# A change to a kernel

A Trainium2 kernel in raw Bass. Each change is traced through the code before it is run; then its result is given, and at the end why.

## The inputs

From the reference program:

~~~python
kernel_name = 'mk_conv_seq_d1_conv_nchw512_dae8b6'
_drawn_inputs = setup_inputs
def setup_inputs(seed: int = 0):
    np.random.seed(seed)
    _w = jnp.asarray
    def _rec_inputs():
        import jax
        import jax.numpy as jnp
        _gk = jax.random.key(seed)
        x = 7.22e-05 + 1 * jax.random.normal(jax.random.fold_in(_gk, 1), (16, 512, 32, 32), jnp.float32)
        return x
    x = _rec_inputs()
    def _L0_conv_setup():
        import jax, jax.numpy as jnp
        import numpy as np
        N_HEADS = 8
        key = jax.random.key(seed)
        k1, k2, k3 = jax.random.split(key, 3)
        B, C, H, W = (16, 512, 32, 32)
        x = jax.random.normal(k1, (B, C, H, W), dtype=jnp.float32)
        w_qkv = jax.random.normal(k2, (C, 3 * C), dtype=jnp.float32) * C ** (-0.5)
        b_qkv = jnp.zeros((3 * C,), dtype=jnp.float32)
        w_proj = jax.random.normal(k3, (C, C), dtype=jnp.float32) * C ** (-0.5)
        b_proj = jnp.zeros((C,), dtype=jnp.float32)
        return {'x': x, 'w_qkv': w_qkv, 'b_qkv': b_qkv, 'w_proj': w_proj, 'b_proj': b_proj}
    _L0_conv_all = _L0_conv_setup()
    _L0_conv_in = {k: v for k, v in _L0_conv_all.items() if k in ('w_qkv', 'b_qkv', 'w_proj', 'b_proj', )}
    del _L0_conv_all
    return {
        "x": x,
        "L0_conv_w_qkv": _L0_conv_in["w_qkv"],
        "L0_conv_b_qkv": _L0_conv_in["b_qkv"],
        "L0_conv_w_proj": _L0_conv_in["w_proj"],
        "L0_conv_b_proj": _L0_conv_in["b_proj"],
    }
def setup_inputs(seed=0):
    import zlib
    import numpy as np
    out = dict(_drawn_inputs(seed))
    spreads = {'L0_conv_b_qkv': (0.0, 0.1), 'L0_conv_b_proj': (0.0, 0.1)}
    factors = {}
    for name, (base, spread) in spreads.items():
        noise = np.random.default_rng([zlib.crc32(name.encode()), seed]).standard_normal(out[name].shape)
        drawn = base * np.exp(spread * noise) if base else spread * noise
        out[name] = jnp.asarray(drawn.astype(out[name].dtype))
    for name, factor in factors.items():
        out[name] = (out[name] * factor).astype(out[name].dtype)
    return out
~~~

## The kernel

This version passes the check below. Parts that the changes do not touch are left out, as marked.

~~~python
import concourse.bass as bass
from concourse import mybir
from contextlib import ExitStack
def attention_kernel(nc, x, w_qkv, b_qkv, w_proj, b_proj, out):
    f32, f32r = mybir.dt.float32, mybir.dt.float32r
    ACT = mybir.ActivationFunctionType
    ALU = mybir.AluOpType
    AXX = mybir.AxisListType.X
    P = 128
    BATCH, C, S = x.shape
    HEADS = 8
    D = C // HEADS
    SCALE = float(D) ** -0.5
    KT = C // P
    NH = 2
    HALF = S // NH
    IT = S // P
    UNITS = HEADS * IT
    HALVES = HEADS * NH
    RING = 3
    XRING = 4
    CHUNKS = KT * NH
    MOVES = 5
    TERMS = [(k, i, j) for k in range(KT) for i, j in ((0, 0), (0, 1), (1, 0))]
    NT = len(TERMS)
    GROUP = {0: ("v", 3), 6: ("out", -8), 8: ("out", -7), 14: ("out", -6), 16: ("out", -5),
             22: ("v", 4), 24: ("v", 5), 30: ("v", 6), 32: ("v", 7),
             38: ("out", -4), 40: ("out", -3), 46: ("out", -2), 48: ("out", -1),
             54: ("v", 8), 56: ("v", 9), 62: ("v", 10)}
    for head in range(HEADS):
# ... lines 31 to 37 stand in the diff
    X_SPLIT = {44 + c: c for c in range(CHUNKS)}
    X_LOAD = {c + (40 if c < XRING else 42): c for c in range(CHUNKS)}
    X_POOL = [c for c in range(CHUNKS) if c % KT < 2]
# ... lines 41 to 47 stand in the diff
    def tile_of(t, b, g):
        n, m = g // KT, g % KT
        return t[b, m * P:(m + 1) * P, n * HALF:(n + 1) * HALF]
    def cols(n):
        return slice(n * HALF, (n + 1) * HALF)
    class Body:
        def __init__(self, b, first=False, final=False, drain=False):
            self.b, self.first, self.drain = b, first, drain
            self.before, self.now, self.ahead = not first, not drain, not final and not drain
        def on(self, i, per):
            return self.before if i < 0 else self.now if i < per else self.ahead
        def at(self, per, i):
            return per * self.b + i if per * self.b + i > 0 else None
        def slot(self, unit, e):
            sums = (unit + 2) // 4
            return 2 * unit + e + (max(1, sums) if self.first and unit >= 0 else sums)
        def sum_slot(self, half):
            return 0 if self.drain else self.slot(4 * half + 5, 1) + 1
# ... lines 66 to 72 stand in the diff
    def bodies(body):
        for b in range(BATCH + 1):
            body(Body(b, first=b == 0, final=b == BATCH - 1, drain=b == BATCH))
    ctx = ExitStack()
    with ctx:
        def sb(name, shape, dt=f32):
            return ctx.enter_context(nc.sbuf_tensor(name, shape, dt))
        def sem(name):
            return ctx.enter_context(nc.semaphore(name))
        def dram(name, shape):
            return nc.dram_tensor(name, shape, f32, kind="Internal").ap()
        wq_d = dram("wq_d", [HEADS, P, 2, KT, P])
        wv_d = dram("wv_d", [2, P, 2, KT, 4 * D])
# ... lines 86 to 89 left out
        wv = sb("wv", [P, 2, KT, 4 * D], f32r)
        wp = [sb(f"wp_{s}", [P, KT, C], f32r) for s in "hl"]
        xs = [sb(f"x_{s}", [P, KT, S], f32r) for s in "hl"]
        v_hl = sb("v_hl", [P, IT, 6, P], f32r)
# ... lines 94 to 105 left out
        ring = [sb(f"ring{i}", [P, HALF]) for i in range(XRING)]
        stage = [sb(f"stage{i}", [P, HALF]) for i in range(2)]
        tmp = sb("tmp", [P, NH, HALF])
        rinv = sb("rinv", [P, NH, HALF])
# ... lines 110 to 112 left out
        s64 = [sb(f"s64_{i}", [D, 8]) for i in range(NH)]
        r64 = [sb(f"r64_{i}", [D, 8]) for i in range(NH)]
        nm = sb("nm", [P, IT], f32r)
        bqk = sb("bqk", [P, HEADS])
        bv = sb("bv", [P, KT])
        bp = sb("bp", [P, KT])
        W = 3 * C
# ... lines 120 to 129 stand in the diff
        ps_o = ctx.enter_context(nc.psum_tensor("ps_o", [P, HALF], f32))
# ... lines 131 to 144 stand in the diff
        wv_loaded = sem("wv_loaded")
        x_loaded = [sem(f"x_loaded{i}") for i in range(XRING)]
        x_high = sem("x_high")
        x_low = [sem(f"x_low{i}") for i in range(2)]
        qk_done = sem("qk_done")
        h_done = sem("h_done")
        l_done = sem("l_done")
        moved = [sem(f"moved{i}") for i in range(2)]
        q2_filled = [sem(f"q2_filled{i}") for i in range(NH)]
        s1_done = sem("s1_done")
        max_done = sem("max_done")
        max_stored = [sem(f"max_stored{i}") for i in range(NH)]
        max_loaded = [sem(f"max_loaded{i}") for i in range(NH)]
# ... lines 158 to 164 left out
        s64_loaded = [sem(f"s64_loaded{i}") for i in range(NH)]
        recip_done = sem("recip_done")
        recip_stored = [sem(f"recip_stored{i}") for i in range(NH)]
# ... lines 168 to 172 left out
        v_done = sem("v_done")
        vh_done = sem("vh_done")
        vl_done = sem("vl_done")
        osh_done = sem("osh_done")
        osl_done = sem("osl_done")
        prod_done = sem("prod_done")
# ... lines 179 to 194 stand in the diff
        def half_rows(half):
            at = half // 2 % 2 * D
            return slice(at, at + D), slice(D - at, P - at)
        block = ctx.enter_context(nc.Block())
        @block.sync
        def _(sp):
            def move_head(head):
                i = head % 2
                for dst, src in ((k1[i][0:D, :], qk_h[D:P, :]), (q1[i][0:D, :], qk_h[0:D, :]),
                                 (k1[i][D:P, :], qk_h[D:P, :]), (q1[i][D:P, :], qk_l[0:D, :]),
                                 (k2[i][D:P, :], qk_l[D:P, :])):
                    sp.dma_start(dst.bitcast(f32), src.bitcast(f32)).then_inc(moved[i], 16)
            def fill_q2(head, n):
                sp.dma_start(q2[D:P, cols(n)].bitcast(f32), q1[head % 2][0:D, cols(n)].bitcast(f32)
# ... lines 209 to 212 left out
            def load_max(n):
                sp.dma_start(q2[0:1, cols(n)].bitcast(f32), max_d[n:n + 1, :]).then_inc(max_loaded[n], 16)
            def load_wq(head):
# ... lines 216 to 242 stand in the diff
            for a in range(2):
                sp.dma_start(bv[a * D:(a + 1) * D, :], bvv[a, 2 * D:3 * D, :],
# ... lines 245 to 269 stand in the diff
                    h, u = divmod(U, IT)
                    if u == 0 and B.now:
                        if (v := at(SLOTS, B.slot(U - 1, 1) + 1)) is not None:
                            sp.wait_ge(st_done, v)
                        else:
                            sp.wait_ge(l_done, QK0)
                        if B.on(h + 1, HEADS):
                            move_head(h + 1)
                        fill_q2(h, 1)
                    if u == 2 and B.now:
                        sp.wait_ge(max_done, at(UNITS, 8 * h + 8))
                        store_max(1)
                    if u == 3 and B.now:
                        sp.wait_ge(max_stored[1], at(16 * HEADS, 16 * (h + 1)))
                        load_max(1)
# ... lines 285 to 290 stand in the diff
                    if u == 6 and B.on(h + 1, HEADS):
                        sp.wait_ge(max_done, at(UNITS, 8 * (h + 1) + 4))
                        store_max(0)
                    if u == 7 and B.on(h + 1, HEADS):
                        sp.wait_ge(max_stored[0], at(16 * HEADS, 16 * (h + 2)))
                        load_max(0)
                    if U % 4 == 2 and B.on(half := (U - 6) // 4, HALVES):
                        n, (rows, _) = half % 2, half_rows(half)
# ... lines 299 to 301 left out
                    if U % 4 == 3 and B.on(half := (U - 7) // 4, HALVES):
                        n = half % 2
                        sp.wait_ge(row_stored[n], at(16 * HEADS, 16 * (half // 2 + 1)))
                        sp.dma_start(s64[n][:], sum_d[n].rearrange("(p c) -> p c", p=D)).then_inc(s64_loaded[n], 16)
                    if U % 4 == 1 and B.on(half := (U - 9) // 4, HALVES):
                        n = half % 2
                        sp.wait_ge(recip_done, at(HALVES, half + 1))
                        sp.dma_start(rinv_d[n].rearrange("(p c) -> p c", p=D), r64[n][:]).then_inc(recip_stored[n], 16)
                    if U % 4 == 2 and B.on(half := (U - 10) // 4, HALVES):
                        n = half % 2
                        rows, _ = half_rows(half)
# ... lines 313 to 321 stand in the diff
                    if U in X_LOAD and B.ahead:
                        c = X_LOAD[U]
                        if c >= XRING:
                            i = (c - XRING) % KT // 2
                            sp.wait_ge(x_low[i], at(KT, KT + (c - XRING) // KT * 2 + (c - XRING) % 2 + 1))
                        elif c == 0:
                            sp.wait_ge(x_low[1], at(KT, KT))
                        sp.dma_start(ring[c % XRING][:], x_chunk(b + 1, c)).then_inc(x_loaded[c % XRING], 16)
# ... lines 330 to 340 left out
        def _(pe):
            def product(bank, left, right, terms):
                for e in terms:
                    k, i, j = TERMS[e]
                    mm = nc.tensor.matmul(bank[:], left(i, k), right(j, k), start=e == 0, stop=e == NT - 1)
                return mm
            def project_qk(bank, head, n, terms):
                return product(bank, lambda i, k: wq[head % 2][:, i, k, :],
                               lambda j, k: xs[j][:, k, cols(n)], terms)
            def project_out(bank, g, terms):
# ... lines 351 to 395 stand in the diff
                held = None if B.first else ("out", -9) if B.drain else ("v", 2)
                for U in range(UNITS):
                    h, u = divmod(U, IT)
                    n, i = u // 4, h % 2
                    if B.now:
                        if u % 4 == 0:
                            pe.wait_ge(q2_filled[n], at(16 * HEADS, 16 * (h + 1)))
                            pe.wait_ge(max_loaded[n], at(16 * HEADS, 16 * (h + 1)))
                        if u == IT - 1 and B.on(h + 2, HEADS):
                            pe.wait_ge(l_done, at(2 * HEADS, 2 * (h + 2) + 2))
                        for e in range(2):
# ... lines 407 to 411 left out
                            nc.tensor.matmul(st[slot % RING][:], k2[i][:, keys], q2[:, cols(n)],
                                             start=False, stop=True).then_inc(st_done, 1)
                    if B.on(event := U + MAX0, UNITS):
                        head, it = divmod(event, IT)
                        if it == 0:
                            pe.wait_ge(moved[head % 2], at(16 * MOVES * HEADS // 2, 16 * MOVES * (head // 2 + 1)))
                        pe.wait_ge(max_done, at(UNITS, event))
                        first_scores(head, it).then_inc(s1_done, 1)
                    kind, i, e = B.group(U)
# ... lines 421 to 426 stand in the diff
                            pe.wait_ge(out_ready, at(8, held[1] + 1))
                    part = range(e * NT // 2, (e + 1) * NT // 2)
# ... lines 429 to 435 stand in the diff
                        mm = project_qk(ps_g, head, n, part)
                        if e == 1:
# ... lines 438 to 445 stand in the diff
                        if e == 0 and i % 4 == 0:
                            pe.wait_ge(osl_done, at(8, i + 4))
                        mm = project_out(ps_g, i + 8, part)
                        if e == 1:
# ... lines 450 to 455 stand in the diff
                        pe.wait_ge(accl_done, at(HALVES, half + 1))
                        nc.tensor.matmul(st[slot % RING][:], ones[:], acc_h[:], start=True, stop=False)
                        nc.tensor.matmul(st[slot % RING][:], ones[:], acc_l[:], start=False, stop=True
                                         ).then_inc(st_done, 1)
                    if B.on(unit := U - 1, UNITS):
                        head, pair = unit // IT % HEADS, unit % 4
                        if head % 4 == 0 and unit % IT < 4:
                            pe.wait_ge(vl_done, at(8, head + pair + 1))
                        if pair == 0 and (v := at(HALVES, unit // 4)) is not None:
                            pe.wait_ge(half_done, v)
                        for e in range(2):
                            slot = unit % 2 * 2 + e
                            values = v_hl[:, 2 * pair + e, V_SLOT[head], :]
                            pe.wait_ge(pl_done, at(2 * UNITS, 2 * unit + e + 1))
                            nc.tensor.matmul(ps_o[:], values, p_h[:, slot, :],
                                             start=pair == 0 and e == 0, stop=False)
                            mm = nc.tensor.matmul(ps_o[:], values, p_l[:, slot, :],
                                                  start=False, stop=pair == 3 and e == 1)
                        mm.then_inc(pv_done, 1)
            bodies(body)
        @block.scalar
        def _(act):
            def qk_high(head, n, bank):
                nc.scalar.activation(qk_h[:, cols(n)], bank[:], ACT.Identity,
                                     bias=bqk[:, head % HEADS:head % HEADS + 1], scale=1.0).then_inc(h_done, 1)
            def v_high(i, bank):
                nc.scalar.activation(v_place(i)[:, :, :, 0:D], bank[:].rearrange("p (j a d) -> p j a d", j=2, a=4),
                                     ACT.Copy).then_inc(vh_done, 1)
            def split_x(c, src):
# ... lines 485 to 510 stand in the diff
                    h, u = divmod(U, IT)
                    if U % 4 == 1 and B.on(half := (U - 5) // 4, HALVES):
                        rows, other = half_rows(half)
                        act.wait_ge(pv_done, at(UNITS, 4 * half + 4))
# ... lines 515 to 526 stand in the diff
                            act.wait_ge(st_done, at(SLOTS, slot + 1))
                            if (v := at(2 * UNITS, 2 * (U - 2) + e + 1)) is not None:
                                act.wait_ge(acc_done, v)
                                act.wait_ge(pl_done, v)
                            nc.scalar.activation(p[:, to, :], st[slot % RING][:], ACT.Exp)
                            if e == 0 and (v := at(UNITS, U - 1)) is not None:
                                act.wait_ge(pv_done, v)
                            nc.scalar.activation(p_h[:, to, :], st[slot % RING][:], ACT.Exp).then_inc(st_free, 1)
                    kind, i, e = B.group(U)
                    if kind == "qk" and e == 1:
                        head, n = divmod(i, 2)
                        act.wait_ge(qk_done, at(16, i + 1))
                        if n == 0:
                            act.wait_ge(moved[(head - 1) % 2],
                                        at(16 * MOVES * HEADS // 2, 16 * MOVES * ((head - 1) // 2 + 1)))
                        qk_high(head, n, ps_g)
                    if kind == "v" and e == 1:
                        act.wait_ge(v_done, at(8, i + 1))
# ... lines 545 to 550 stand in the diff
                    if U % 4 == 1 and B.on(half := (U - 5) // 4, HALVES):
                        slot, (rows, _) = B.sum_slot(half), half_rows(half)
# ... lines 553 to 558 stand in the diff
                        if (n, k) == (1, 0):
                            act.wait_ge(prod_done, at(8, KT - 8))
                        nc.scalar.copy(os_h[:, k, :], o[:, k, cols(n)]).then_inc(osh_done, 1)
            bodies(body)
        @block.vector
        def _(dve):
            def qk_low(head, n, bank):
                nc.vector.scalar_tensor_tensor(out=qk_l[:, cols(n)], in0=bank[:],
                                               scalar=bqk[:, head % HEADS:head % HEADS + 1],
                                               in1=qk_h[:, cols(n)].bitcast(f32),
                                               op0=ALU.add, op1=ALU.subtract).then_inc(l_done, 1)
            def v_low(i, bank):
                v = v_place(i)
                nc.vector.tensor_tensor(v[:, :, :, D:P], bank[:].rearrange("p (j a d) -> p j a d", j=2, a=4),
                                        v[:, :, :, 0:D].bitcast(f32), ALU.subtract).then_inc(vl_done, 1)
            def add_probs(B, unit, e):
                probs = p[:, unit % 2 * 2 + e, :]
                dve.wait_ge(st_free, B.at(SLOTS, B.slot(unit, e) + 1))
                if unit % 4 == 0 and e == 0:
                    if (v := B.at(HALVES, unit // 4)) is not None:
                        dve.wait_ge(accl_done, v)
                    nc.vector.tensor_copy(acc[:], probs).then_inc(acc_done, 1)
                else:
                    dve.wait_ge(acc_done, B.at(2 * UNITS, 2 * unit + e))
                    nc.vector.tensor_tensor(acc[:], acc[:], probs, ALU.add).then_inc(acc_done, 1)
            def maximum(it):
                nc.vector.tensor_reduce(nm[:, it:it + 1], s1[:], AXX, ALU.max, negate=True).then_inc(max_done, 1)
            nc.vector.memset(ones[:].bitcast(f32), 1.0)
# ... lines 587 to 618 stand in the diff
                    h, u = divmod(U, IT)
                    if U % 4 == 1 and B.on(half := (U - 5) // 4, HALVES):
                        rows, _ = half_rows(half)
                        dve.wait_ge(acch_done, at(HALVES, half + 1))
                        nc.vector.tensor_tensor(acc_l[:], acc[:], acc_h[:].bitcast(f32), ALU.subtract
                                                ).then_inc(accl_done, 1)
                        dve.wait_ge(half_moved, at(HALVES, half + 1))
                        nc.vector.tensor_tensor(tmp[rows, half % 2, :], ps_o[rows, :], tmp[rows, half % 2, :],
                                                ALU.add).then_inc(half_done, 1)
                    if B.on(unit := U - 1, UNITS):
                        add_probs(B, unit, 0)
                    if B.on(event := U + MAX0, UNITS):
# ... lines 631 to 637 stand in the diff
                    if U % 4 == 0 and B.on(half := (U - 8) // 4, HALVES):
# ... lines 639 to 644 stand in the diff
                        qk_low(i // 2, i % 2, ps_g)
                    if kind == "v" and e == 1:
                        dve.wait_ge(vh_done, at(8, i + 1))
                        v_low(i, ps_g)
                    if kind == "out" and e == 1:
                        g = i + 8
                        dve.wait_ge(prod_done, at(8, i + 1))
                        dve.wait_ge(res_loaded[g % 2], at(16 * KT, 16 * (g // 2 + 1) - 16 * KT))
# ... lines 653 to 664 stand in the diff
            def split_x(c, src):
                k, n = c % KT, c // KT
                nc.gpsimd.tensor_tensor(xs[1][:, k, cols(n)], src, xs[0][:, k, cols(n)].bitcast(f32),
                                        ALU.subtract).then_inc(x_low[k // 2], 1)
# ... lines 669 to 674 stand in the diff
                    if B.now:
                        for e in range(2):
                            to = U % 2 * 2 + e
                            pool.wait_ge(st_free, at(SLOTS, B.slot(U, e) + 1))
                            if e == 0 and (v := at(UNITS, U - 1)) is not None:
                                pool.wait_ge(pv_done, v)
                            nc.gpsimd.tensor_tensor(p_l[:, to, :], p[:, to, :], p_h[:, to, :].bitcast(f32),
                                                    ALU.subtract).then_inc(pl_done, 1)
                    if U % 16 in (3, 7) and B.on(pair := (U - 19) // 16, KT):
                        n = U % 16 // 4
                        pool.wait_ge(half_done, at(HALVES, 4 * pair + 2 + n + 1))
                        for odd in range(2):
                            pool.wait_ge(rinv_loaded[2 * odd + n], at(16 * KT, 16 * (pair + 1)))
# ... lines 688 to 719 left out
~~~

## The check

Each version is built for the chip and then run in the instruction-level simulator with its race detector on. The run must end, and the outputs must be finite and agree with the reference within bounds. A version can fail by a data race, a semaphore race, a deadlock, NaN or inf, wrong values, a read of memory that it has not written, or a refusal by the build. The simulator fills memory that was never written with NaN and refuses most reads of bytes that still belong to an earlier tile. The race detector takes semaphore waits and drains, with what follows from them, as order. Queue order serves between TensorE's matmuls and transposes, except in the row-tile case below; on another engine it does not order a compute instruction's write after an earlier compute instruction's read, whatever the distance. It also counts as data races, when nothing orders them, two engines on one PSUM bank and 32-partition quadrant, reads included; two matmuls from different row tiles of one tiling mode into one bank and quadrant; and two Pool instructions in which different Q7 cores both read or both write the same 16 partitions, the cores being counted from each operand's start partition. A wait on an engine's compute instruction covers its earlier compute instructions. Most reads of SBUF or PSUM bytes last written under another tensor's name are refused, padding included.

## Change 1, to the kernel above

~~~diff
--- before.py
+++ after.py
@@ -31,7 +31,7 @@
         for n in range(NH):
             GROUP[8 * head + 2 + 2 * n] = ("qk", 2 * (head + 2) + n)
     PER_BATCH = {"qk": 16, "v": 8, "out": 8}
-    QK0, V0, MAX0 = 4, 3, 6
+    QK0, V0, MAX0 = 4, 4, 6
     V_HEADS = [0, 1, 2, 3, 6, 7, 4, 5]
     V_SLOT = [2, 3, 4, 5, 2, 3, 0, 1]
     V_FROM = (2, 0)
@@ -41,7 +41,9 @@
     OS_SPLIT = {1: (0, 0), 2: (0, 1), 3: (0, 2), 4: (0, 3), 18: (1, 0), 19: (1, 1), 20: (1, 2), 21: (1, 3)}
     RES_LOAD = {3: (0, 1), 11: (2,), 12: (3,), 35: (4,), 36: (5,), 43: (6,), 44: (7,)}
     OUT_STORE = {8: 0, 10: 1, 16: 2, 18: 3, 40: 4, 42: 5, 48: 6, 50: 7}
-    W_PARTS = 5
+    QK_PARTS, V_PARTS = 2, 3
+    WP_SPLIT = {13 + k: k for k in range(KT)}
+    BIAS_SUM, BIAS_ADD = 14, 16
     def x_chunk(b, c):
         k, n = c % KT, c // KT
         return x[b, k * P:(k + 1) * P, n * HALF:(n + 1) * HALF]
@@ -66,7 +68,7 @@
         def group(self, unit):
             for e in range(2):
                 kind, i = GROUP.get(unit - e, (None, 0))
-                if kind and self.on(i, PER_BATCH[kind]):
+                if kind and self.on(i, PER_BATCH[kind]) and not (self.first and kind == "v" and i < V0):
                     return kind, i, e
             return None, 0, 0
     SLOTS = 2 * UNITS + HALVES
@@ -120,10 +122,19 @@
         o_flat = o[:].rearrange("p a b -> p (a b)")
         os_flat = os_hl[:].rearrange("p i a b -> p (i a b)")
         p_hl_flat = p_hl[:].rearrange("p i a b -> p (i a b)")
-        w_stage = [o_flat[:, k % 2 * W:(k % 2 + 1) * W].rearrange("p (h c) -> p h c", h=HEADS) for k in range(KT)]
-        w_split = [(os_flat, p_hl_flat)[k % 2] for k in range(KT)]
-        wp_stage = o_flat[:, 0:KT * C].rearrange("p (k n) -> p k n", k=KT)
-        x_stage = [p[:, c, :] for c in range(4)] + [t[:] for t in ring]
+        p_flat = p[:].rearrange("p a b -> p (a b)")
+        v_flat = v_hl[:].rearrange("p j s c -> p (j s c)")
+        wp_flat = [t[:].rearrange("p k c -> p (k c)") for t in wp]
+        QKW, VW = 2 * HEADS * P, 2 * C
+        w_stage = [t.rearrange("p (h c) -> p h c", h=HEADS)
+                   for t in (o_flat[:, 0:W], o_flat[:, W:2 * W], p_flat[:, 0:W], o_flat[:, 0:W])]
+        qk_split = [t.rearrange("p (s h c) -> p s h c", s=2, h=HEADS)
+                    for t in (v_flat[:, 0:QKW], p_hl_flat[:, 0:QKW], wp_flat[0], os_flat[:, 0:QKW])]
+        v_split = [t.rearrange("p (s h d) -> p s h d", s=2, h=HEADS)
+                   for t in (os_flat[:, QKW:QKW + VW], os_flat[:, QKW + VW:QKW + 2 * VW], wp_flat[1][:, 0:VW],
+                             wp_flat[1][:, VW:2 * VW])]
+        wp_stage = o_flat[:, W:W + KT * C].rearrange("p (k n) -> p k n", k=KT)
+        x_stage = [t[:] for t in ring] + [t[:, n, :] for t in (tmp, rinv) for n in range(NH)]
         X_FIRST = [k + n * KT for k in range(KT) for n in range(NH)]
         st = [ctx.enter_context(nc.psum_tensor(f"st{i}", [P, HALF], f32)) for i in range(RING)]
         s1 = ctx.enter_context(nc.psum_tensor("s1", [P, S], f32))
@@ -131,14 +142,20 @@
         acc = ctx.enter_context(nc.psum_tensor("acc", [P, HALF], f32))
         ps_g = ctx.enter_context(nc.psum_tensor("ps_g", [P, HALF], f32))
         qk_banks = [ps_o, acc, st[0], st[1]]
-        v_banks = [ps_g, st[2], ps_o]
+        v_banks = [ps_g, st[2], ps_o, acc]
         const_loaded = sem("const_loaded")
         x_staged = [sem(f"x_staged{c}") for c in range(CHUNKS)]
         w_loaded = [sem(f"w_loaded{k}") for k in range(KT)]
         wp_loaded = sem("wp_loaded")
-        w_high = sem("w_high")
-        w_low = sem("w_low")
-        w_stored = [sem(f"w_stored{i}") for i in range(2)]
+        wqk_high = sem("wqk_high")
+        wqk_low = sem("wqk_low")
+        wv_high = sem("wv_high")
+        wv_low = sem("wv_low")
+        wv_last = sem("wv_last")
+        wqk_stored = [sem(f"wqk_stored{k}") for k in range(KT)]
+        wv_stored = sem("wv_stored")
+        wp_high = sem("wp_high")
+        bias_summed = sem("bias_summed")
         ready = sem("ready")
         bias_done = sem("bias_done")
         wq_loaded = [sem(f"wq_loaded{i}") for i in range(2)]
@@ -179,16 +196,12 @@
         out_ready = sem("out_ready")
         res_loaded = [sem(f"res_loaded{i}") for i in range(2)]
         stored = [sem(f"stored{i}") for i in range(2)]
-        def w_parts(k):
-            qk = [w_split[k][:, s * HEADS * P:(s + 1) * HEADS * P].rearrange("p (h c) -> p h c", h=HEADS)
-                  for s in range(2)]
-            v = [w_split[k][:, 2 * HEADS * P + s * C:2 * HEADS * P + (s + 1) * C].rearrange("p (h d) -> p h d", h=HEADS)
-                 for s in range(2)]
-            return [([t[:, :, 0:D] for t in qk], w_stage[k][:, :, 0:D], SCALE),
-                    ([t[:, :, D:P] for t in qk], w_stage[k][:, :, D:P], 1.0)] + [
-                    ([t[:, to:to + count, :] for t in v],
-                     w_stage[k][:, V_HEADS[to]:V_HEADS[to] + count, P:P + D], 1.0)
-                    for to, count in ((0, 4), (4, 2), (6, 2))]
+        def qk_parts(k):
+            return [([qk_split[k][:, s, :, i * D:(i + 1) * D] for s in range(2)],
+                     w_stage[k][:, :, i * D:(i + 1) * D], (SCALE, 1.0)[i]) for i in range(2)]
+        def v_parts(k):
+            return [([v_split[k][:, s, to:to + count, :] for s in range(2)],
+                     w_stage[k][:, V_HEADS[to]:V_HEADS[to] + count, P:P + D]) for to, count in ((0, 4), (4, 2), (6, 2))]
         def v_place(i):
             half, pair = i // 4 % 2, i % 4
             return v_hl[:, 2 * pair:2 * pair + 2, V_FROM[half]:V_FROM[half] + 4, :]
@@ -216,27 +229,31 @@
                 sp.dma_start(wq[head % 2][:].bitcast(f32), wq_d[head % HEADS]).then_inc(wq_loaded[head % 2], 16)
             def load_wv(half):
                 sp.dma_start(wv[:].bitcast(f32), wv_d[half]).then_inc(wv_loaded, 16)
-            def store_w(k):
+            def load_w(k):
+                sp.dma_start(w_stage[k], w_qkv[k * P:(k + 1) * P, :].rearrange("p (h c) -> p h c", h=HEADS)
+                             ).then_inc(w_loaded[k], 16)
+            def store_wqk(k):
+                sp.wait_ge(wqk_low, QK_PARTS * (k + 1))
                 for s in range(2):
-                    qk = w_split[k][:, s * HEADS * P:(s + 1) * HEADS * P].rearrange("p (h c) -> p h c", h=HEADS)
-                    v = w_split[k][:, 2 * HEADS * P + s * C:2 * HEADS * P + (s + 1) * C]
-                    sp.dma_start(wq_d[:, :, s, k, :].rearrange("h p c -> p h c"), qk.bitcast(f32)
-                                 ).then_inc(w_stored[k % 2], 16)
-                    sp.dma_start(wv_d[:, :, s, k, :].rearrange("a p c -> p a c"),
-                                 v.rearrange("p (a c) -> p a c", a=2).bitcast(f32)).then_inc(w_stored[k % 2], 16)
+                    sp.dma_start(wq_d[:, :, s, k, :].rearrange("h p c -> p h c"), qk_split[k][:, s].bitcast(f32)
+                                 ).then_inc(wqk_stored[k], 16)
+            def store_wv(k):
+                for s in range(2):
+                    sp.dma_start(wv_d[:, :, s, k, :].rearrange("a p (h d) -> p a h d", h=4),
+                                 v_split[k][:, s].rearrange("p (a h) d -> p a h d", a=2).bitcast(f32)
+                                 ).then_inc(wv_stored, 16)
             for i in range(2):
                 sp.sem_inc(stored[i], 16)
             sp.sem_inc(st_done, 1)
             sp.sem_inc(st_free, 1)
             for k in range(KT):
-                if k >= 2:
-                    sp.wait_ge(w_low, W_PARTS * (k - 1))
-                sp.dma_start(w_stage[k], w_qkv[k * P:(k + 1) * P, :].rearrange("p (h c) -> p h c", h=HEADS)
-                             ).then_inc(w_loaded[k], 16)
+                if k < KT - 1:
+                    load_w(k)
                 for c in (k, k + KT):
                     sp.dma_start(x_stage[c], x_chunk(0, c)).then_inc(x_staged[c], 16)
-                if k >= 2:
-                    store_w(k - 2)
+            sp.wait_ge(wqk_low, QK_PARTS)
+            sp.wait_ge(wv_low, V_PARTS)
+            load_w(KT - 1)
             bq = b_qkv.rearrange("(h c) -> c h", c=3 * D)
             sp.dma_start(bqk[:], bq[0:P, :], allow_slow_non_contiguous=True).then_inc(const_loaded, 16)
             bvv = b_qkv.rearrange("(k a c) -> a c k", a=2, c=3 * D)
@@ -245,25 +262,21 @@
                              allow_slow_non_contiguous=True).then_inc(const_loaded, 16)
             sp.dma_start(bp[:], b_proj.rearrange("(m c) -> c m", c=P),
                          allow_slow_non_contiguous=True).then_inc(const_loaded, 16)
-            for k in (2, 3):
-                sp.wait_ge(w_low, W_PARTS * (k + 1))
-                store_w(k)
-            sp.dma_start(wp_stage, w_proj.rearrange("(k p) n -> p k n", p=P)).then_inc(wp_loaded, 16)
-            for i in range(2):
-                sp.wait_ge(w_stored[i], 16 * 4 * 2)
-            load_wq(0)
-            load_wq(1)
-            load_wv(0)
+            store_wqk(0)
             sp.wait_ge(l_done, 2)
             move_head(0)
-            sp.wait_ge(qk_done, 2)
-            load_wq(2)
+            store_wqk(1)
             sp.wait_ge(moved[0], 16 * MOVES)
             fill_q2(0, 0)
+            store_wqk(2)
+            store_wqk(3)
             sp.wait_ge(max_done, 4)
             store_max(0)
             sp.wait_ge(max_stored[0], 16)
             load_max(0)
+            for k in range(KT):
+                sp.wait_ge(wqk_stored[k], 16 * 2)
+            load_wq(2)
             def body(B):
                 b, at = B.b, B.at
                 for U in range(UNITS):
@@ -285,6 +298,11 @@
                     if u == 3 and B.on(h + 3, HEADS):
                         sp.wait_ge(qk_done, at(2 * HEADS, 2 * (h + 1) + 2))
                         load_wq(h + 3)
+                    if U == 3 and B.first:
+                        sp.wait_ge(wv_low, V_PARTS * 3)
+                        sp.wait_ge(wv_last, V_PARTS)
+                        for k in range(KT):
+                            store_wv(k)
                     if u == 4 and B.on(h + 1, HEADS):
                         sp.wait_ge(st_done, at(SLOTS, B.slot(U - 1, 1) + 1))
                         fill_q2(h + 1, 0)
@@ -313,9 +331,13 @@
                         sp.wait_ge(recip_stored[n], at(16 * HEADS, 16 * (half // 2 + 1)))
                         sp.dma_start(rinv[rows, n, :], rinv_d[n:n + 1, :].broadcast_to([D, HALF])
                                      ).then_inc(rinv_loaded[half % 4], 16)
-                    if U == 4 and B.now:
+                    if U == (8 if B.first else 4):
+                        if B.first:
+                            sp.wait_ge(wv_stored, 16 * 2 * KT)
                         sp.wait_ge(v_done, at(8, 4))
                         load_wv(1)
+                    if U == 9 and B.first:
+                        sp.dma_start(wp_stage, w_proj.rearrange("(k p) n -> p k n", p=P)).then_inc(wp_loaded, 16)
                     if U == 36 and B.ahead:
                         sp.wait_ge(v_done, at(8, 8))
                         load_wv(0)
@@ -351,45 +373,48 @@
                 m = g % KT
                 return product(bank, lambda i, k: wp[i][:, k, m * P:(m + 1) * P],
                                lambda j, k: os_hl[:, j, k, :], terms)
-            def project_v(bank, pair, tile):
+            def project_v(bank, pair, tile, weights):
                 for e in range(NT):
                     k, i, j = TERMS[e]
                     at = (2 * pair + tile) * P
                     mm = nc.tensor.matmul(bank[:, tile * 4 * D:(tile + 1) * 4 * D], xs[j][:, k, at:at + P],
-                                          wv[:, i, k, :], start=e == 0, stop=e == NT - 1)
+                                          weights(i, k), start=e == 0, stop=e == NT - 1)
                 return mm
             def first_scores(head, it):
                 for n in range(NH):
                     mm = nc.tensor.matmul(s1[:, cols(n)], q1[head % 2][:, it // 4 * HALF + it % 4:(it // 4 + 1) * HALF:4],
                                           k1[head % 2][:, cols(n)], start=True, stop=True)
                 return mm
-            for i in range(2):
-                pe.wait_ge(x_low[i], KT)
-            for i in range(QK0):
-                if i % 2 == 0:
-                    pe.wait_ge(wq_loaded[i // 2], 16)
-                project_qk(qk_banks[i], i // 2, i % 2, range(NT)).then_inc(qk_done, 1)
-            pe.wait_ge(wp_loaded, 16)
-            pe.wait_ge(const_loaded, 16 * 4)
-            for m in range(KT):
-                for k in range(KT):
-                    mm = nc.tensor.matmul(s1[:, m:m + 1], wp_stage[:, k, m * P:(m + 1) * P], bv[:, k:k + 1],
-                                          start=k == 0, stop=k == KT - 1)
-            mm.then_inc(s1_done, 1)
-            pe.wait_ge(wv_loaded, 16)
-            for i in range(V0):
-                if i == 2:
-                    pe.wait_ge(l_done, 1)
-                project_v(v_banks[i], i, 0)
-                project_v(v_banks[i], i, 1).then_inc(v_done, 1)
+            def first_v(pair, tile):
+                return project_v(v_banks[pair], pair, tile, lambda i, k: v_split[k][:, i, 0:4, :])
+            for k in range(KT):
+                pe.wait_ge(x_low[k // 2], NH * (k % 2 + 1))
+                pe.wait_ge(wqk_low, QK_PARTS * (k + 1))
+                for i in range(QK0):
+                    for e in range(k * NT // KT, (k + 1) * NT // KT):
+                        _, part, j = TERMS[e]
+                        mm = nc.tensor.matmul(qk_banks[i][:], qk_split[k][:, part, i // 2, :], xs[j][:, k, cols(i % 2)],
+                                              start=e == 0, stop=e == NT - 1)
+                    if k == KT - 1:
+                        mm.then_inc(qk_done, 1)
+            pe.wait_ge(wv_low, V_PARTS * 3)
+            pe.wait_ge(wv_last, V_PARTS)
+            for tile in range(2):
+                mm = first_v(0, tile)
+            mm.then_inc(v_done, 1)
             pe.wait_ge(moved[0], 16 * MOVES)
-            pe.wait_ge(bias_done, 2)
             for it in range(MAX0):
                 if it:
                     pe.wait_ge(max_done, it)
                 first_scores(0, it).then_inc(s1_done, 1)
+                pair, tile = 1 + it // 2, it % 2
+                if pair > 1:
+                    pe.wait_ge(l_done, pair - 1)
+                mm = first_v(pair, tile)
+                if tile == 1:
+                    mm.then_inc(v_done, 1)
             pe.wait_ge(l_done, QK0)
-            pe.wait_ge(vl_done, V0)
+            pe.wait_ge(vl_done, 2)
             pe.wait_ge(ready, 1)
             def body(B):
                 b, at = B.b, B.at
@@ -421,6 +446,8 @@
                     if kind and e == 0 and held:
                         if held[0] == "qk":
                             pe.wait_ge(l_done, at(16, held[1] + 1))
+                        elif held[0] == "bias":
+                            pe.wait_ge(bias_done, 2)
                         elif held[0] == "v":
                             pe.wait_ge(vl_done, at(8, held[1] + 1))
                         else:
@@ -429,7 +456,7 @@
                     if kind == "qk":
                         head, n = divmod(i, 2)
                         if e == 0:
-                            pe.wait_ge(wq_loaded[head % 2], at(16 * HEADS // 2, 16 * (head // 2 + 1)))
+                            pe.wait_ge(wq_loaded[head % 2], at(16 * HEADS // 2, 16 * (head // 2)))
                             if head == HEADS:
                                 for j in range(2):
                                     pe.wait_ge(x_low[j], at(KT, KT + 2 * (n + 1)))
@@ -438,8 +465,8 @@
                             mm.then_inc(qk_done, 1)
                     elif kind == "v":
                         if e == 0 and i % 4 == 0:
-                            pe.wait_ge(wv_loaded, at(16 * 2, 16 * (i // 4 + 1)))
-                        mm = project_v(ps_g, i % 4, e)
+                            pe.wait_ge(wv_loaded, at(16 * 2, 16 * (i // 4)))
+                        mm = project_v(ps_g, i % 4, e, lambda i, k: wv[:, i, k, :])
                         if e == 1:
                             mm.then_inc(v_done, 1)
                     elif kind == "out":
@@ -450,6 +477,18 @@
                             mm.then_inc(prod_done, 1)
                     if kind:
                         held = (kind, i)
+                    if U == BIAS_SUM and B.first:
+                        pe.wait_ge(l_done, held[1] + 1)
+                        pe.wait_ge(wp_loaded, 16)
+                        pe.wait_ge(const_loaded, 16 * 4)
+                        for m in range(KT):
+                            for k in range(KT):
+                                mm = nc.tensor.matmul(ps_g[:, m:m + 1], wp_stage[:, k, m * P:(m + 1) * P], bv[:, k:k + 1],
+                                                      start=k == 0, stop=k == KT - 1)
+                        mm.then_inc(bias_summed, 1)
+                        held = ("bias", 0)
+                    if U == 1 and B.first:
+                        pe.wait_ge(vl_done, V0)
                     if U % 4 == 1 and B.on(half := (U - 5) // 4, HALVES):
                         slot = B.sum_slot(half)
                         pe.wait_ge(st_free, at(SLOTS, slot - 2))
@@ -485,26 +524,25 @@
                 nc.scalar.activation(xs[0][:, c % KT, cols(c // KT)], src, ACT.Copy).then_inc(x_high, 1)
             for k in range(KT):
                 act.wait_ge(w_loaded[k], 16)
-                if k >= 2:
-                    act.wait_ge(w_stored[k % 2], 16 * 4)
-                for dst, src, scale in w_parts(k):
-                    nc.scalar.activation(dst[0], src, ACT.Copy, scale=scale).then_inc(w_high, 1)
+                for dst, src, scale in qk_parts(k):
+                    nc.scalar.activation(dst[0], src, ACT.Copy, scale=scale).then_inc(wqk_high, 1)
                 for c in (k, k + KT):
                     act.wait_ge(x_staged[c], 16)
                     split_x(c, x_stage[c])
-            act.wait_ge(wp_loaded, 16)
-            for i in range(2):
-                nc.scalar.activation(wp[0][:, 2 * i:2 * i + 2, :], wp_stage[:, 2 * i:2 * i + 2, :],
-                                     ACT.Copy).then_inc(w_high, 1)
+                for dst, src in v_parts(k):
+                    nc.scalar.activation(dst[0], src, ACT.Copy).then_inc(wv_high, 1)
             act.wait_ge(bias_done, 1)
             for i in range(QK0):
                 if i == 2:
-                    for j in range(V0):
-                        act.wait_ge(v_done, j + 1)
-                        v_high(j, v_banks[j])
                     act.wait_ge(moved[0], 16 * MOVES)
                 act.wait_ge(qk_done, i + 1)
                 qk_high(i // 2, i % 2, qk_banks[i])
+            act.wait_ge(wqk_stored[0], 16 * 2)
+            for i in range(V0):
+                act.wait_ge(v_done, i + 1)
+                v_high(i, v_banks[i])
+            act.wait_ge(wv_low, V_PARTS * 3)
+            act.wait_ge(wqk_stored[1], 16 * 2)
             def body(B):
                 b, at = B.b, B.at
                 for U in range(UNITS):
@@ -515,12 +553,6 @@
                         if (v := at(8, 2 * (half // 4) + half % 2 - 1)) is not None:
                             act.wait_ge(norm_done, v)
                         nc.scalar.copy(tmp[rows, half % 2, :], ps_o[other, :]).then_inc(half_moved, 1)
-                    if U in X_SPLIT and B.ahead:
-                        c = X_SPLIT[U]
-                        i = c % XRING
-                        act.wait_ge(x_loaded[i], at(16 * CHUNKS // XRING, 16 * (c // XRING + 1)))
-                        act.wait_ge(qk_done, at(16, 15 + c // KT))
-                        split_x(c, ring[i][:])
                     if B.now:
                         for e in range(2):
                             slot, to = B.slot(U, e), U % 2 * 2 + e
@@ -545,6 +577,13 @@
                         if (v := at(UNITS, (-16, 16, 48)[i // 4])) is not None:
                             act.wait_ge(pv_done, v)
                         v_high(i, ps_g)
+                    if U in WP_SPLIT and B.first:
+                        k = WP_SPLIT[U]
+                        act.wait_ge(wp_loaded, 16)
+                        for j in (2, 3):
+                            act.wait_ge(wqk_stored[j], 16 * 2)
+                        act.wait_ge(wv_stored, 16 * 2 * KT)
+                        nc.scalar.activation(wp[0][:, k, :], wp_stage[:, k, :], ACT.Copy).then_inc(wp_high, 1)
                     if U % 4 == 0 and B.on(half := (U - 4) // 4, HALVES):
                         act.wait_ge(acc_done, at(2 * UNITS, 8 * half + 8))
                         nc.scalar.copy(acc_h[:], acc[:]).then_inc(acch_done, 1)
@@ -553,6 +592,12 @@
                         row = slice(rows.start, rows.start + 1)
                         act.wait_ge(st_done, at(SLOTS, slot + 1))
                         nc.scalar.copy(rinv[row, half % 2, :], st[slot % RING][row, :]).then_inc(st_free, 1)
+                    if U in X_SPLIT and B.ahead:
+                        c = X_SPLIT[U]
+                        i = c % XRING
+                        act.wait_ge(x_loaded[i], at(16 * CHUNKS // XRING, 16 * (c // XRING + 1)))
+                        act.wait_ge(qk_done, at(16, 15 + c // KT))
+                        split_x(c, ring[i][:])
                     if U in OS_SPLIT and B.before:
                         n, k = OS_SPLIT[U]
                         act.wait_ge(norm_done, at(8, 2 * k + n + 1 - 8))
@@ -587,32 +632,41 @@
             nc.vector.memset(q2[0:D, :].bitcast(f32), 0.0)
             for i in range(2):
                 nc.vector.memset(k2[i][0:D, :].bitcast(f32), 0.0)
-            for k in range(KT):
-                for part, (dst, src, scale) in enumerate(w_parts(k)):
-                    dve.wait_ge(w_high, W_PARTS * k + part + 1)
+            def w_low_qk(k):
+                for part, (dst, src, scale) in enumerate(qk_parts(k)):
+                    dve.wait_ge(wqk_high, QK_PARTS * k + part + 1)
                     nc.vector.scalar_tensor_tensor(out=dst[1], in0=src, scalar=scale, in1=dst[0].bitcast(f32),
-                                                   op0=ALU.mult, op1=ALU.subtract).then_inc(w_low, 1)
+                                                   op0=ALU.mult, op1=ALU.subtract).then_inc(wqk_low, 1)
+            def w_low_v(k):
+                for part, (dst, src) in enumerate(v_parts(k)):
+                    dve.wait_ge(wv_high, V_PARTS * k + part + 1)
+                    nc.vector.tensor_tensor(dst[1], src, dst[0].bitcast(f32), ALU.subtract).then_inc(wv_low, 1)
+            w_low_qk(0)
+            w_low_v(0)
+            w_low_qk(1)
+            w_low_qk(2)
+            w_low_v(1)
+            w_low_qk(3)
+            dve.wait_ge(const_loaded, 16 * 4)
+            nc.vector.tensor_scalar(bqk[0:D, :], bqk[0:D, :], SCALE, None, ALU.mult).then_inc(bias_done, 1)
+            dve.wait_ge(bias_done, 1)
+            for i in range(2):
+                dve.wait_ge(h_done, i + 1)
+                qk_low(0, i, qk_banks[i])
+            w_low_v(2)
             for i in range(2):
                 nc.vector.memset(k2[i][0:1, :].bitcast(f32), 1.0).then_inc(ready, 1)
-            dve.wait_ge(const_loaded, 16 * 4)
-            nc.vector.tensor_scalar(bqk[0:D, :], bqk[0:D, :], SCALE, None, ALU.mult).then_inc(bias_done, 1)
-            for i in range(2):
-                dve.wait_ge(w_high, W_PARTS * KT + i + 1)
-                nc.vector.tensor_tensor(wp[1][:, 2 * i:2 * i + 2, :], wp_stage[:, 2 * i:2 * i + 2, :],
-                                        wp[0][:, 2 * i:2 * i + 2, :].bitcast(f32), ALU.subtract).then_inc(w_low, 1)
-            dve.wait_ge(bias_done, 1)
-            dve.wait_ge(s1_done, 1)
-            nc.vector.tensor_tensor(bp[:], s1[:, 0:KT], bp[:], ALU.add).then_inc(bias_done, 1)
-            for i in range(QK0):
-                if i == 2:
-                    for j in range(V0):
-                        dve.wait_ge(vh_done, j + 1)
-                        v_low(j, v_banks[j])
-                dve.wait_ge(h_done, i + 1)
-                qk_low(i // 2, i % 2, qk_banks[i])
             for it in range(MAX0):
-                dve.wait_ge(s1_done, it + 2)
+                if it == 4:
+                    for i in range(2):
+                        dve.wait_ge(h_done, i + 3)
+                        qk_low(1, i, qk_banks[i + 2])
+                dve.wait_ge(s1_done, it + 1)
                 maximum(it)
+            for i in range(V0):
+                dve.wait_ge(vh_done, i + 1)
+                v_low(i, v_banks[i])
+            dve.wait_ge(vl_done, V0)
             def body(B):
                 b, at = B.b, B.at
                 for U in range(UNITS):
@@ -631,7 +685,7 @@
                         head, it = divmod(event, IT)
                         if it % 4 == 0 and (v := at(16 * HEADS, 16 * head)) is not None:
                             dve.wait_ge(max_stored[it // 4], v)
-                        dve.wait_ge(s1_done, at(UNITS, event + 2))
+                        dve.wait_ge(s1_done, at(UNITS, event + 1))
                         maximum(it)
                     if B.on(unit := U - 1, UNITS):
                         add_probs(B, unit, 1)
@@ -639,6 +693,20 @@
                         n = half % 2
                         dve.wait_ge(s64_loaded[n], at(16 * HEADS, 16 * (half // 2 + 1)))
                         nc.vector.reciprocal(r64[n][:], s64[n][:]).then_inc(recip_done, 1)
+                    if U in X_SPLIT and B.ahead and X_SPLIT[U] not in X_POOL:
+                        c = X_SPLIT[U]
+                        k, n = c % KT, c // KT
+                        dve.wait_ge(x_high, at(CHUNKS, CHUNKS + c + 1))
+                        nc.vector.tensor_tensor(xs[1][:, k, cols(n)], ring[c % XRING][:], xs[0][:, k, cols(n)].bitcast(f32),
+                                                ALU.subtract).then_inc(x_low[1], 1)
+                    if U in WP_SPLIT and B.first:
+                        k = WP_SPLIT[U]
+                        dve.wait_ge(wp_high, k + 1)
+                        nc.vector.tensor_tensor(wp[1][:, k, :], wp_stage[:, k, :], wp[0][:, k, :].bitcast(f32),
+                                                ALU.subtract)
+                    if U == BIAS_ADD and B.first:
+                        dve.wait_ge(bias_summed, 1)
+                        nc.vector.tensor_tensor(bp[:], ps_g[:, 0:KT], bp[:], ALU.add).then_inc(bias_done, 1)
                     kind, i, e = B.group(U)
                     if kind == "qk" and e == 1:
                         dve.wait_ge(h_done, at(16, i + 1))
@@ -653,12 +721,6 @@
                         nc.vector.scalar_tensor_tensor(out=stage[g % 2][:], in0=ps_g[:],
                                                        scalar=bp[:, g % KT:g % KT + 1], in1=stage[g % 2][:],
                                                        op0=ALU.add, op1=ALU.add).then_inc(out_ready, 1)
-                    if U in X_SPLIT and B.ahead and X_SPLIT[U] not in X_POOL:
-                        c = X_SPLIT[U]
-                        k, n = c % KT, c // KT
-                        dve.wait_ge(x_high, at(CHUNKS, CHUNKS + c + 1))
-                        nc.vector.tensor_tensor(xs[1][:, k, cols(n)], ring[c % XRING][:], xs[0][:, k, cols(n)].bitcast(f32),
-                                                ALU.subtract).then_inc(x_low[1], 1)
             bodies(body)
         @block.gpsimd
         def _(pool):
@@ -669,6 +731,9 @@
             for i, c in enumerate(X_FIRST):
                 pool.wait_ge(x_high, i + 1)
                 split_x(c, x_stage[c])
+            for part, (dst, src) in enumerate(v_parts(KT - 1)):
+                pool.wait_ge(wv_high, V_PARTS * (KT - 1) + part + 1)
+                nc.gpsimd.tensor_tensor(dst[1], src, dst[0].bitcast(f32), ALU.subtract).then_inc(wv_last, 1)
             def body(B):
                 b, at = B.b, B.at
                 for U in range(UNITS):
~~~

### Trace

1. The diff, in order:
   - `V0` 3 to 4; `W_PARTS` split into `QK_PARTS`, `V_PARTS`; `WP_SPLIT` (U 13..16), `BIAS_SUM` 14, `BIAS_ADD` 16.
   - `group` skips first-body v with `i < V0`.
   - Staging re-homed: `w_stage` in `o`, `p`; `qk_split` in `v_hl`, `p_hl`, `wp[0]`, `os_hl`; `v_split` in `os_hl`, `wp[1]`; `x_stage` in `ring`, `tmp`, `rinv`.
   - `v_banks` gains `acc`; new semaphores.
   - SP: prologue stores and loads reordered; `store_wv` at U=3, `load_wv(1)` condition changed, `wp_stage` load at U=9.
   - PE: q/k and v prologue taken from split weights; `wq_loaded`, `wv_loaded` counts shifted; bias matmuls at U=14.
   - ACT and DVE: reordered prologue, wp split inside the body, x split moved.
   - DVE `s1_done` count lowered by one; Pool takes the v low part for k=3.

2. Does the new staging overwrite live bytes? `w_stage[3]` reuses `o_flat[:, 0:1536]` of stage 0. SP first runs `sp.wait_ge(wqk_low, QK_PARTS)` and `sp.wait_ge(wv_low, V_PARTS)`, values 2 and 3, which DVE gives after its k=0 reads, themselves after ACT's. `w_stage[2]` is `p_flat[:, 0:1536]`; ACT waits `wv_low` 9 before the body writes `p`. `qk_split[0]` lies in `v_hl`; ACT waits `qk_done` 4 and `wqk_stored[0]` 32 before `v_high`. `qk_split[1]` in `p_hl` is covered by `wqk_stored[1]` 32. Those uses close.

3. Prologue progress. ACT at k=3 needs `w_loaded[3]`, which SP issues after DVE's k=0 work, and that needs only ACT's k=0. DVE then runs qk1, qk2, v1, qk3, each after an ACT step that does not wait on it. PE takes k=0 with `x_low[0]` 2 and `wqk_low` 2, and k=3 with `x_low[1]` 4 and `wqk_low` 8. NT is 12, so k covers e 3k..3k+2, agreeing with `TERMS`. Four accumulation groups are open in four separate banks, so the clearing that the Trainium skill's page "PSUM — Partial Sum Buffer" ascribes to a first matmul does not cross them.

4. Can `first_v` deadlock with the maxima? it=2 needs `l_done` 1 (`ps_o`); it=4 needs `l_done` 2 (`acc`) and `max_done` 4. DVE finishes `maximum(3)` before waiting `h_done` 3; ACT gives that after `moved[0]` 80 and `qk_done` 3. No cycle. `v_done` reaches 4, then `vl_done` 4.

5. Bank hand-over into the first body: `st[0]`, `st[1]` need `l_done` 4, and `ps_g`, `st[2]` need `vl_done` 2; PE waits both. `ps_o` is first rewritten at U=1, after `if U == 1 and B.first: pe.wait_ge(vl_done, V0)`. DVE waits `vl_done` 4 before writing `acc`. This closes.

6. Shifted counts. `wq_loaded[0]` now receives heads 2, 4, 6, 8: head 2 waits 16, head 8 waits 64, batch 1 head 2 waits 64+16=80, the fifth load. `wv_loaded`: i=4 waits 16 (the U=8 load), i=8 waits 32 (the U=36 load), batch 1 i=4 waits 48. `s1_done` loses the bias increment, so it+1 and event+1 match. The counts hold in these trips.

7. The wp path: SP loads `o_flat[:, 1536:3584]` at U=9, after waiting `wv_low` 9 at U=3, so stage 1 is finished. ACT waits `wp_loaded`, `wqk_stored[2]`, `wqk_stored[3]` and `wv_stored` 128 before writing `wp[0]`; DVE follows `wp_high`. At U=14 PE waits `l_done` 8 for `ps_g`; the next user at U=18 waits `bias_done` 2, which DVE gives at U=16 after the last wp part. This too is ordered.

8. The changed `load_wv(1)` condition. Before: `if U == 4 and B.now:`. Now: `if U == (8 if B.first else 4):`, with `B.first` alone tested within and no `B.now` left. Which bodies reach it? `for b in range(BATCH + 1)` makes b=0..16, and b=16 is `drain=True`. The SP loop `for U in range(UNITS)` goes directly to `h, u = divmod(U, IT)`, and the `if` stands at the same level as `if U == 36 and B.ahead`. So it is taken at U=8 for b=0, at U=4 for b=1..15, and at U=4 for b=16.

9. What does b=16 wait for? `sp.wait_ge(v_done, at(8, 4))` with `at` = 8*16+4 = 132. The increments of `v_done`:
   - Prologue: 1 + 3 = 4.
   - b=0: i=4..10, since i=3 is skipped: 7, total 11.
   - b=1..14: i=3..10, 8 each, total 11 + 112 = 123.
   - b=15, `final`: `ahead` is false, so i=8..10 drop out; i=3..7 give 5, total 128.
   - b=16: `now` and `ahead` are both false, so no v group is on: 0.
   
   The total is 128.

10. Could another line raise `v_done`? The printed increments are the two prologue ones and `if e == 1: mm.then_inc(v_done, 1)` in the v branch, which `B.group` gates. Of the groups, PE in the drain runs only the out ones with i < 0. The SP `sem_inc` lines raise `stored`, `st_done` and `st_free` only. So 132 is never reached. For comparison, b=15 waits 124: the count through b=14 is 123 and `("v", 3)` at U=0 adds one, so that trip passes.

11. Consequence: SP stops at U=4 of the drain. The last batch's stores, `OUT_STORE` at U=8 onward, sit behind that wait on the same queue. No engine can supply the four missing increments, whatever the schedule.

12. Weighing: the staging reuses, the bank hand-overs and the shifted counts close on quoted waits. The `v_done` wait of 132 against 128 increments is certain on every schedule. The forecast is a hang of SP in the drain body.

Verdict before the run: it deadlocks (chance of passing: 3 in 100).

### Result

The version deadlocked.

~~~text
DeadlockException: Deadlock detected!
simulate(): machine quiescent with 39 timeline(s) still parked — deadlock:
  core 0 I-31413: parked on SemWait { wait: SyncWait { sync_type: semaphore, id: 178, ant_name: Some("out_ready"), wait_mode: sem_ge_imm, wait_value: Some(123), wait_reg: None }, receive_overhead_ns: 29 }
  core 0 I-46230: parked on SemWait { wait: SyncWait { sync_type: semaphore, id: 177, ant_name: Some("prod_done"), wait_mode: sem_ge_imm, wait_value: Some(124), wait_reg: None }, receive_overhead_ns: 8 }
~~~

## Trying a fix

Steps 8 to 11 found this. The printed `out_ready` 123 and `prod_done` 124 fit PE at U=16 and ACT at U=18 of b=16, downstream of SP's unprinted `v_done` wait. The `load_wv(1)` trip needs its lost `B.now`; neighbouring new trips carry `B.first`.

~~~diff
--- before.py
+++ after.py
@@ -332,5 +332,5 @@
                         sp.dma_start(rinv[rows, n, :], rinv_d[n:n + 1, :].broadcast_to([D, HALF])
                                      ).then_inc(rinv_loaded[half % 4], 16)
-                    if U == (8 if B.first else 4):
+                    if U == (8 if B.first else 4) and B.now:
                         if B.first:
                             sp.wait_ge(wv_stored, 16 * 2 * KT)
~~~

The drain now skips the wait for 132, so SP reaches the residual loads from g=2 on and `OUT_STORE`. Bodies 0 to 15 keep their trips: b=0 waits 4 and b=15 waits 124, both reached. `wv_loaded` loses only a load that nobody used. The remaining risk is a wrong value in the re-homed staging or a race in the rest of the drain that the hang hid, since part of the code is left out; the printed waits close those reuses. Chance of passing: 84 in 100.

The patched version passed the check.

The run confirms that the hang is gone and that no race or wrong value lay behind it in the simulator; the patched version was not run on a chip. The patch cures the fault: SP no longer waits in the drain for a count that cannot come. It adds no order and gives up no part of the change. That the stop held back the residual loads from g=2 on and `OUT_STORE` rests on left-out lines.

## Why change 1 failed

The rule comes from the code: a wait for at least a count passes only if the increments already given, together with those that the active groups can still give, reach that count. `B.now` protected the old line, because it kept the drain, which has no v group, away from it. A chip would hang too: the Trainium skill's "Debugging Trainium Hangs" lists unsatisfiable semaphore waits as a cause of hangs (chip not run).

The trace in hindsight. The forecast was right, and by the real cause. Steps 8 to 10 decided it, and their sum 4 + 7 + 112 + 5 = 128 recounts correctly.

Step 11 rested on left-out lines for the stores. The message rather points first to the residual load for g=2, which `RES_LOAD` places at U=11: groups -8 and -7 were served and -6 was not. The line that issues that load is left out too, so this is likely, not shown.

The patched version keeps the new staging, bank hand-overs and shifted counts of steps 2 to 7, so its pass supports those closures in the simulator.

To carry over. When a body's condition is rewritten to treat the first trip specially, evaluate it in the drain trip as well, and compare each wait it now reaches with the increments given so far plus those that the active groups can still give.
